# A change to a kernel

A Trainium2 kernel in Tile for eight cores. Each change is traced through the code before it is run; then its result is given, and at the end why.

## The inputs

From the reference program:

~~~python
kernel_name = 'mk_prb_d1_jaxref_r8_33c943'
~~~

The reference program's inputs, by name, type and shape, before any split over the cores:

~~~text
L0_attn_hidden_states: bfloat16 [16, 512, 128]
L0_attn_Wq: bfloat16 [128, 128]
L0_attn_bq: bfloat16 [128]
L0_attn_Wk: bfloat16 [32, 128]
L0_attn_bk: bfloat16 [32]
L0_attn_Wv: bfloat16 [32, 128]
L0_attn_bv: bfloat16 [32]
L0_attn_Wo: bfloat16 [128, 128]
L0_attn_bo: bfloat16 [128]
L0_ffn_w_gate: bfloat16 [352, 128]
L0_ffn_w_up: bfloat16 [352, 128]
L0_ffn_w_down: bfloat16 [128, 352]
~~~

## The kernel

This version passes the check below.

~~~python
import numpy as np
import ml_dtypes
import concourse.bass as bass
from concourse.libnrt import PhysicalAddress, get_dma_mask_from_physical, logical_to_physical_core_id
from concourse import mybir
DT = mybir.dt
F32, BF16, F16, U16, U32 = DT.float32, DT.bfloat16, DT.float16, DT.uint16, DT.uint32
A = mybir.AluOpType
AF = mybir.ActivationFunctionType
AX = mybir.AxisListType.X
SEQ, D, NB = 512, 128, 2
I, IB = 352, 22
EPS = 1e-5
SC = 1.0 / float(np.sqrt(8.0))
BETA = 2.0
DEN_LO = 1e-30
RAW_HI = 75.0 * float(np.sqrt(8.0))
ET = mybir.EngineType
def input_shard_spec():
    return {"L0_attn_hidden_states": (("core_a", "core_b", "hbm"), None, None)}
def _rope_table():
    inv = 1.0 / 10000.0 ** (np.arange(0, 8, 2, dtype=np.float32) / 8)
    pos = np.arange(SEQ, dtype=np.float32)
    ang = pos[:, None] * inv[None, :].astype(np.float32)
    s, c = np.sin(ang), np.cos(ang)
    t = np.concatenate([c, c, -s, s], -1).astype(np.float32)
    return np.ascontiguousarray(t.reshape(128, 4 * 16))
def kernel(tc, ins, outs):
    nc = tc.nc
    dve, act, pool, pe, sync = nc.vector, nc.scalar, nc.gpsimd, nc.tensor, nc.sync
    x_d = ins["L0_attn_hidden_states"]
    W = {k: ins["L0_attn_" + k] for k in ("Wq", "bq", "Wk", "bk", "Wv", "bv", "Wo", "bo")}
    wg_d, wu_d, wd_d = (ins["L0_ffn_w_" + k] for k in ("gate", "up", "down"))
    out_d = outs[0]
    ident_d = nc.inline_tensor(np.eye(128).astype(ml_dtypes.bfloat16), name="c_ident")
    rope_d = nc.inline_tensor(_rope_table(), name="c_rope")
    with (
        tc.tile_pool(name="const", bufs=1) as cp,
        tc.tile_pool(name="work", bufs=2) as wp,
        tc.tile_pool(name="psum", bufs=1, space=bass.MemoryType.PSUM) as pp,
    ):
        recv = cp.tile([128, 8, NB, 4, 128], BF16, name="recv")
        with tc.collective(replica_groups=[list(range(8))], shared_outs=[recv[:]], sems=3) as cc:
            if True:
                emit(tc, cc, cp, wp, pp, recv, nc, dve, act, pool, pe, sync, x_d, W, wg_d, wu_d, wd_d, out_d, ident_d, rope_d)
def emit(tc, cc, cp, wp, pp, recv, nc, dve, act, pool, pe, sync, x_d, W, wg_d, wu_d, wd_d, out_d, ident_d, rope_d):
    def side(shape, dt, name):
        return pp.tile(shape, dt, name=name, tag="side", bufs=2)
    def sring(name, shape=(128, 1024), dt=F32):
        return pp.tile(list(shape), dt, name=name, tag="S", bufs=2)
    ident = cp.tile([128, 128], BF16, name="ident")
    rope = cp.tile([128, 4, 16], F32, name="rope")
    xb = [cp.tile([128, 4, 128], BF16, name=f"xb{b}") for b in range(NB)]
    wq_sb = cp.tile([128, 128], BF16, name="wq_sb")
    wkv_sb = cp.tile([64, 128], BF16, name="wkv_sb")
    wo_sb = cp.tile([128, 128], BF16, name="wo_sb")
    b4 = cp.tile([4, 192], BF16, name="b4")
    bq4 = cp.tile([4, 128], BF16, name="bq4")
    bo1 = cp.tile([1, 128], BF16, name="bo1")
    wgu_sb = cp.tile([88, 8, 128], BF16, name="wgu_sb")
    wd_sb = cp.tile([128, I], BF16, name="wd_sb")
    def ld_x(b):
        sync.dma_start(out=xb[b][:], in_=x_d[b, :, :].rearrange("(p j) d -> p j d", j=4))
    def row4(v):
        return v[:].rearrange("(p n) -> p n", p=1).to_broadcast([4, v.shape[0]])
    warm = cp.tile([128, 1], F32, name="warm")
    dve.memset(warm[:], 0.0)
    act.activation(warm[:], warm[:], AF.Exp)
    ld_x(0)
    sync.dma_start(out=ident[:], in_=ident_d[:, :])
    sync.dma_start(out=wq_sb[:], in_=W["Wq"][:, :])
    sync.dma_start(out=wkv_sb[0:32, :], in_=W["Wk"][:, :])
    sync.dma_start(out=wkv_sb[32:64, :], in_=W["Wv"][:, :])
    sync.dma_start(out=rope[:], in_=rope_d[:, :].rearrange("p (j c) -> p j c", j=4))
    sync.dma_start(out=bq4[:], in_=row4(W["bq"]))
    sync.dma_start(out=b4[:, 128:160], in_=row4(W["bk"]))
    sync.dma_start(out=b4[:, 160:192], in_=row4(W["bv"]))
    sync.dma_start(out=wgu_sb[:, 0:4, :], in_=wg_d[:, :].rearrange("(c p) k -> p c k", p=88))
    sync.dma_start(out=wgu_sb[:, 4:8, :], in_=wu_d[:, :].rearrange("(c p) k -> p c k", p=88))
    ld_x(1)
    sync.dma_start(out=wd_sb[:], in_=wd_d[:, :])
    sync.dma_start(out=wo_sb[:], in_=W["Wo"][:, :])
    sync.dma_start(out=bo1[:], in_=W["bo"][:].rearrange("(p n) -> p n", p=1))
    mhalf = cp.tile([128, 4], F32, name="mhalf")
    cmat = cp.tile([128, 128], F32, name="cmat")
    ones = cp.tile([128, 128], BF16, name="ones")
    ones_f = cp.tile([128, 128], F32, name="ones_f")
    ident16 = cp.tile([128, 128], F16, name="ident16")
    ident4 = cp.tile([128, 128], F32, name="ident4")
    ones_pad = cp.tile([128, 56], BF16, name="ones_pad")
    q_pad = [cp.tile([128, 4, 16, 32], BF16, name=f"q_pad{b}") for b in range(NB)]
    k_pad = [cp.tile([128, 4, 4, 32], BF16, name=f"k_pad{b}") for b in range(NB)]
    vpad = [cp.tile([128, 4, 4, 56], BF16, name=f"vpad{b}") for b in range(NB)]
    def zero(eng, t, pat):
        eng.memset(t.rearrange(pat).bitcast(F32), 0.0)
    pool.memset(mhalf[:], -0.5)
    zero(dve, q_pad[0][:], "p j h d -> p (j h d)")
    dve.memset(cmat[:], BETA / (8.0 * SEQ))
    zero(pool, k_pad[0][:], "p j g d -> p (j g d)")
    zero(pool, vpad[0][:], "p j g d -> p (j g d)")
    pool.memset(k_pad[0][:, :, :, 8:9], 1.0)
    def late_consts():
        zero(pool, q_pad[1][:], "p j h d -> p (j h d)")
        zero(pool, k_pad[1][:], "p j g d -> p (j g d)")
        zero(pool, vpad[1][:], "p j g d -> p (j g d)")
        pool.memset(k_pad[1][:, :, :, 8:9], 1.0)
    wqkvT = cp.tile([128, 192], BF16, name="wqkvT")
    def centre(w, n, nm):
        acc = cp.tile([128, 1], F32, name=f"cacc_{nm}")
        junk = wp.tile([128, 128], BF16, name="cjunk")
        act.activation(junk[0:n, :], w[:], AF.Copy, scale=-1.0 / D, accum_out=acc[0:n, :])
        act.activation(w[:], w[:], AF.Identity, bias=acc[0:n, :])
    woT = cp.tile([128, 128], BF16, name="woT")
    def prep_wo():
        ps = side([128, 128], BF16, "wops")
        pe.transpose(ps[:], wo_sb[:], ident[:])
        dve.tensor_copy(woT[:], ps[:])
    brow4 = cp.tile([4, 4, 192], BF16, name="brow4")
    def prep_bias():
        act.copy(
            b4[:, 0:128].rearrange("p (h g d) -> p g h d", g=4, h=4), bq4[:].rearrange("p (g h d) -> p g h d", g=4, h=4)
        )
        for j in range(4):
            act.activation(brow4[:, j, :], b4[:], AF.Copy, scale=ident4[0:4, j : j + 1])
    wguT = cp.tile([128, 2, 352], F16, name="wguT")
    wdT = cp.tile([128, 3, 128], BF16, name="wdT")
    def grid_v(a, shape, nm):
        v = wp.tile(shape, F32, name=f"v_{nm}", tag="wv", bufs=3)
        dve.tensor_scalar(v[:].bitcast(U32), a.bitcast(U32), 0x7F800000, 0x00400000, A.bitwise_and, A.bitwise_or)
        dve.tensor_scalar(v[:], v[:], 1.5, float(2**22), A.max, A.mult)
        return v
    def grid_q(a, v):
        pool.tensor_tensor(a, a, v[:], A.add)
        pool.tensor_tensor(a, a, v[:], A.subtract)
    def wscale(src, shape_b, nm, mulfin):
        bm = wp.tile(shape_b, F32, name=f"bm_{nm}", tag="wbm")
        dve.tensor_reduce(bm[:], src, AX, A.max, apply_absolute_value=True)
        s = wp.tile(shape_b, F32, name=f"s_{nm}", tag="wsc")
        dve.tensor_scalar(s[:], bm[:], 1.0 / 6.0, 1e-12, A.mult, A.max)
        r = wp.tile(shape_b, F32, name=f"r_{nm}", tag="wr")
        dve.reciprocal(r[:], s[:])
        dve.tensor_scalar(r[:], r[:], 1.0 - 2.0**-21, None, A.mult)
        if mulfin != 1.0:
            dve.tensor_scalar(s[:], s[:], mulfin, None, A.mult)
        return s, r
    wq16, wst = {}, {}
    def w_scale(w):
        if w == "d":
            src, n, nb = wd_sb[:].rearrange("p (b i) -> p b i", i=16), 128, IB
        else:
            src, n, nb = wgu_sb[:, 4 * w : 4 * w + 4, :].rearrange("p c (b i) -> p (c b) i", i=16), 88, 32
        s, r = wscale(src, [n, nb], f"w{w}", 0.5 if w == "d" else 1.0)
        a = wp.tile([n, nb, 16], F32, name="wa", tag="wa", bufs=3)
        pool.tensor_tensor(a[:], src, r[:].unsqueeze(2).to_broadcast([n, nb, 16]), A.mult)
        wst[w] = (a, s, n, nb)
    def w_v(w):
        a, s, n, nb = wst[w]
        v = grid_v(a[:], [n, nb, 16], f"w{w}")
        grid_q(a[:], v)
        if w == "d":
            wq = wp.tile([128, 352], BF16, name="wdq", tag="wdq")
            o = wq[:].rearrange("p (i b) -> p b i", b=IB)
        else:
            wq = wp.tile([88, 4, 128], F16, name="wq16", tag="wq16")
            o = wq[:].rearrange("p c (b i) -> p (c b) i", i=16)
        pool.tensor_tensor(o, a[:], s[:].unsqueeze(2).to_broadcast([n, nb, 16]), A.mult)
        wq16[w] = wq
    def w_tr(w):
        ps = side([128, 352], F16, "wgps")
        for c in range(4):
            pe.transpose(ps[:, 88 * c : 88 * c + 88], wq16[w][:, c, :], ident16[0:88, 0:88])
        dve.tensor_copy(wguT[:, w, :].rearrange("p (i b) -> p i b", b=IB), ps[:].rearrange("p (b i) -> p i b", i=16))
    def wd_tr():
        ps = side([128, 3, 128], BF16, "wdps")
        for c, n in enumerate((128, 128, 96)):
            pe.transpose(ps[0:n, c, :], wq16["d"][:, 128 * c : 128 * c + n], ident[:])
        dve.tensor_copy(wdT[:, 0:2, :], ps[:, 0:2, :])
        dve.tensor_copy(wdT[0:96, 2, :], ps[0:96, 2, :])
    st = [dict() for _ in range(NB)]
    def front(b, fast):
        S = st[b]
        xps = side([128, 512], BF16, "xps")
        for j in range(4):
            pe.transpose(xps[:, 128 * j : 128 * j + 128], xb[b][:, j, :], ident[:])
        stats = wp.tile([128, 4, 6], F32, name="stats")
        mv = cp.tile([128, 4, 2], F32, name=f"mv{b}")
        for j in range(4):
            dve.bn_stats(stats[:, j, :], xb[b][:, j, :])
        for j in range(4):
            dve.bn_aggr(mv[:, j, :], stats[:, j, :])
        ve = wp.tile([128, 4], F32, name="ve")
        dve.tensor_scalar(ve[:], mv[:, :, 1], EPS, None, A.add)
        rstd = cp.tile([128, 4], F32, name=f"rstd{b}")
        pool.tensor_tensor(rstd[:], ve[:], mhalf[:], A.pow)
        sd = wp.tile([128, 4], BF16, name="sd")
        pool.tensor_tensor(sd[:], ve[:], rstd[:], A.mult)
        rp = wp.tile([128, 4, 16], F32, name="rp")
        pool.tensor_tensor(rp[:], rope[:], rstd[:].unsqueeze(2).to_broadcast([128, 4, 16]), A.mult)
        S.update(mv=mv, rstd=rstd)
        if fast:
            dve.tensor_copy(ident4[:], ident[:])
            centre(wq_sb, 128, "q")
        xT = wp.tile([128, 512], BF16, name="xT")
        (act.copy if fast else dve.tensor_copy)(xT[:], xps[:])
        if fast:
            centre(wkv_sb, 64, "kv")
            ps = side([128, 192], BF16, "wps")
            pe.transpose(ps[:, 0:128], wq_sb[:], ident[:])
            pe.transpose(ps[:, 128:192], wkv_sb[:], ident[0:64, 0:64])
            act.copy(
                wqkvT[:, 0:128].rearrange("p (h g d) -> p g h d", g=4, h=4),
                ps[:, 0:128].rearrange("p (g h d) -> p g h d", g=4, h=4),
            )
            act.copy(wqkvT[:, 128:192], ps[:, 128:192])
            prep_bias()
            xcentre(b)
            xq_a(b)
            pool.tensor_copy(ident16[:], ident[:])
            late_consts()
        yield
        yield
        yield
        yield
        sps = side([4, 128], BF16, "sps4")
        pe.transpose(sps[:], sd[:], ident[:])
        sdT = wp.tile([4, 128], BF16, name="sdT")
        (act.copy if fast else dve.tensor_copy)(sdT[:], sps[:])
        yield
        yield
        if fast:
            t = sring("qkvps", (128, 4, 256))
            parts = [(t, 0, 4)]
        else:
            parts = [(None, 0, 2), (None, 2, 2)]
        t1 = wp.tile([128, 4, 20, 8], BF16, name="t1")
        t2 = wp.tile([128, 4, 20, 8], BF16, name="t2")
        for t, j0, nj in parts:
            if t is None:
                t = side([128, 2, 256], F32, "qkvps1")
            for j in range(nj):
                pe.matmul(
                    t[:, j, 0:192], xT[:, 128 * (j0 + j) : 128 * (j0 + j) + 128], wqkvT[:], start=(j % 2 == 0),
                    stop=False, skip_group_check=True,
                )
            for j in range(nj):
                pe.matmul(
                    t[:, j, 0:192], sdT[:], brow4[:, j0 + j, :], start=False, stop=(j % 2 == 1), skip_group_check=True
                )
            js = slice(j0, j0 + nj)
            qk = t[:, :, 0:160].rearrange("p j (h d) -> p j h d", d=8)
            for lo, hi in ((16, 20), (0, 16)) if fast else ((0, 20),):
                n = hi - lo
                dve.tensor_tensor(
                    t1[:, js, lo:hi, :], qk[:, :, lo:hi, :], rp[:, js, 0:8].unsqueeze(2).to_broadcast([128, nj, n, 8]),
                    A.mult,
                )
                for o in range(2):
                    dve.tensor_tensor(
                        t2[:, js, lo:hi, 4 * o : 4 * o + 4], qk[:, :, lo:hi, 1 - o :: 2],
                        rp[:, js, 8 + 4 * o : 12 + 4 * o].unsqueeze(2).to_broadcast([128, nj, n, 4]), A.mult,
                    )
                if fast and lo:
                    k_add(b, t1, t2, dve)
            if fast:
                for j in range(4):
                    act.activation(
                        vpad[b][:, j, :, 24:32], t[:, j, 160:192].rearrange("p (g d) -> p g d", d=8), AF.Copy,
                        scale=rstd[:, j : j + 1],
                    )
            else:
                dve.tensor_tensor(
                    vpad[b][:, js, :, 24:32], t[:, :, 160:192].rearrange("p j (g d) -> p j g d", d=8),
                    rstd[:, js].unsqueeze(2).unsqueeze(2).to_broadcast([128, nj, 4, 8]), A.mult,
                )
            yield
            yield
            yield
        if not fast:
            k_add(b, t1, t2, dve)
        dve.tensor_tensor(q_pad[b][:, :, :, 0:8], t1[:, :, 0:16, :], t2[:, :, 0:16, :], A.add)
        yield
        yield
        yield
        ss = wp.tile([128, 4, 20], F32, name="ss")
        kps = side([128, 4], F32, "kps")
        kr = wp.tile([128, 4], F32, name="kr")
        dve.tensor_reduce(ss[:, :, 16:20], k_pad[b][:, :, :, 0:8], AX, A.add, apply_absolute_value=True)
        for j in range(4):
            pe.matmul(kps[:], cmat[:], ss[:, j, 16:20], start=(j == 0), stop=(j == 3))
        kT = cp.tile([128, 512], BF16, name=f"kT{b}")
        qT = cp.tile([128, 4, 512], BF16, name=f"qT{b}")
        kq = side([128, 512], BF16, "kTps")
        for j in range(4):
            pe.transpose(kq[:, 128 * j : 128 * j + 128], k_pad[b][:, j, :, :], ident[:])
        (act.copy if fast else dve.tensor_copy)(kT[:], kq[:])
        dve.tensor_reduce(ss[:, :, 0:16], q_pad[b][:, :, :, 0:8], AX, A.add, apply_absolute_value=True)
        dve.tensor_scalar(kr[:], kps[:], -1.0, None, A.mult)
        dve.tensor_tensor(
            q_pad[b][:, :, :, 8].rearrange("p j (h g) -> p j h g", g=4),
            ss[:, :, 0:16].rearrange("p j (h g) -> p j h g", g=4),
            kr[:].unsqueeze(1).unsqueeze(1).to_broadcast([128, 4, 4, 4]),
            A.mult,
        )
        S.update(kT=kT, qT=qT)
        yield
        yield
        yield
        for h in range(4):
            q_tr(b, h, act.copy if fast and h % 2 else dve.tensor_copy)
            yield
            yield
    def k_add(b, t1, t2, eng):
        eng.tensor_tensor(k_pad[b][:, :, :, 0:8], t1[:, :, 16:20, :], t2[:, :, 16:20, :], A.add)
    def q_tr(b, h, cpy):
        qT = st[b]["qT"]
        ps = side([128, 512], BF16, "qTps")
        for j in range(4):
            pe.transpose(
                ps[:, 128 * j : 128 * j + 128], q_pad[b][:, j, 4 * h : 4 * h + 4, :], ident[:]
            )
        cpy(qT[:, h, :], ps[:])
    def mk_units(b):
        u = [(0, (h,), 0, 512) for h in range(4)]
        if b == 0:
            return u + [(j, (h,), 0, 512) for j in range(1, 4) for h in range(4)]
        for lo in (0, 256):
            u += [(j, (2 * hp, 2 * hp + 1), lo, 256) for j in range(1, 4) for hp in range(2)]
        return u
    units = [mk_units(b) for b in range(NB)]
    NSPEC = 7
    def s_mm(b, n, g, o):
        S = st[b]
        j, hs, lo, w = units[b][n]
        r = S["qT"][32 * g : 32 * g + 32, hs[0] : hs[0] + len(hs), lo : lo + w]
        pe.matmul(
            o, S["kT"][32 * g : 32 * g + 32, 128 * j : 128 * j + 128], r, start=True, stop=True, tile_position=(32 * g, 0)
        )
    def pv(b, n, g, P):
        j, hs, lo, w = units[b][n]
        half, gg = g // 2, g % 2
        bank = st[b]["XY"][half]
        nq, dq = (gg, 2 + gg) if half == 0 else (2 + gg, gg)
        last = n == len(units[b]) - 1
        for i, h in enumerate(hs):
            o = 24 - 8 * h
            for pos, wgt in ((nq, vpad[b][:, j, g, o : o + 32]), (dq, ones_pad[:, o : o + 32])):
                pe.matmul(
                    bank[32 * pos : 32 * pos + 32, lo : lo + w], wgt, P[:, i * w : i * w + w], start=(n == 0), stop=last,
                    skip_group_check=True, tile_position=(0, 32 * pos),
                )
    halves = [(b, n, half) for b in range(NB) for n in range(len(units[b])) for half in range(2)]
    def attention():
        pend = []
        def flush(k):
            for _ in range(min(k, len(pend))):
                b, n, half, P = pend.pop(0)
                if n == 0 and half == 0:
                    st[b]["XY"] = [pp.tile([128, 512], F32, name=f"{nm}{b}", tag=nm) for nm in "XY"]
                for gg in range(2):
                    pv(b, n, 2 * half + gg, P[:, 512 * gg : 512 * gg + 512])
        def s_half(k):
            b, n, half = halves[k]
            t = sring("sps")
            for gg in range(2):
                s_mm(b, n, 2 * half + gg, t[:, 512 * gg : 512 * gg + 512])
            return t
        cur = s_half(0)
        for k, (b, n, half) in enumerate(halves):
            P = wp.tile([128, 1024], BF16, name="P", tag="P", bufs=10)
            act.activation(P[:], cur[:], AF.Exp, scale=SC)
            pend.append((b, n, half, P))
            nxt = s_half(k + 1) if k + 1 < len(halves) else None
            while pend[0][0] != b:
                flush(1)
            late = b == 1 and n < 3
            if late:
                if len(pend) > 6:
                    flush(1)
            else:
                flush(max(0, min(2, len(pend) - 1)))
            cur = nxt
            if n == NSPEC - 1 and half == 1:
                flush(len(pend))
                repair(b, k + 1, cur)
            yield k
        flush(len(pend))
        yield len(halves)
    def check_high(b):
        S = st[b]
        sq = wp.tile([128, 4, 20, 8], BF16, name="sq")
        pool.tensor_tensor(sq[:, :, 16:20, :], k_pad[b][:, :, :, 0:8], k_pad[b][:, :, :, 0:8], A.mult)
        pool.tensor_tensor(sq[:, :, 0:16, :], q_pad[b][:, :, :, 0:8], q_pad[b][:, :, :, 0:8], A.mult)
        yield
        s2 = wp.tile([128, 4, 20], F32, name="s2")
        dve.tensor_reduce(s2[:], sq[:], AX, A.add)
        km = wp.tile([128, 4], F32, name="km")
        dve.tensor_reduce(km[:], s2[:, :, 16:20].rearrange("p j g -> p g j"), AX, A.max)
        yield
        ps = side([128, 128], F32, "kmps")
        pe.transpose(ps[0:4, :], km[:], ident4[:])
        kx = wp.tile([4, 4], F32, name="kx")
        dve.tensor_reduce(kx[:, 0:1], ps[0:4, :], AX, A.max)
        dve.tensor_scalar(kx[:], ident4[0:4, 0:4], kx[:, 0:1], None, A.mult)
        yield
        ps2 = side([128, 4], F32, "kmps2")
        pe.matmul(ps2[:], ones_f[0:4, :], kx[:], start=True, stop=True)
        k2 = wp.tile([128, 4], F32, name="k2")
        dve.tensor_scalar(k2[:], ps2[:], 1.02, None, A.mult)
        u2 = wp.tile([128, 4, 16], F32, name="u2")
        dve.tensor_tensor(
            u2[:].rearrange("p j (h g) -> p j h g", g=4),
            s2[:, :, 0:16].rearrange("p j (h g) -> p j h g", g=4),
            k2[:].unsqueeze(1).unsqueeze(1).to_broadcast([128, 4, 4, 4]),
            A.mult,
        )
        c2 = wp.tile([128, 4, 16], F32, name="c2")
        dve.tensor_scalar(c2[:], q_pad[b][:, :, :, 8], -1.0, RAW_HI, A.mult, A.add)
        dve.tensor_tensor(c2[:], c2[:], c2[:], A.mult)
        dve.tensor_tensor(u2[:], u2[:], c2[:], A.is_gt)
        fl = cp.tile([128, 2], F32, name=f"fl{b}")
        dve.tensor_reduce(fl[:, 0:1], u2[:].rearrange("p j h -> p (j h)"), AX, A.max)
        S["fl"] = fl
        yield
    def check_low(b):
        S = st[b]
        mn = wp.tile([128, 1], F32, name="mn")
        dve.tensor_reduce(mn[64:128, :], S["XY"][0][64:128, :], AX, A.min)
        dve.tensor_reduce(mn[0:64, :], S["XY"][1][0:64, :], AX, A.min)
        dve.tensor_scalar(S["fl"][:, 1:2], mn[:], DEN_LO, None, A.is_lt)
    def check_flag(b):
        S = st[b]
        ps = side([1, 2], F32, "flps")
        pe.matmul(ps[:], ones_f[:, 0:1], S["fl"][:], start=True, stop=True)
        m = wp.tile([1, 1], F32, name="flm")
        dve.tensor_reduce(m[:], ps[:], AX, A.max)
        fi = cp.tile([1, 1], DT.int32, name=f"fi{b}")
        dve.tensor_scalar(fi[:], m[:], 1.0, None, A.min)
        S["fi"] = fi
    def repair(b, k, cur):
        S = st[b]
        r = nc.values_load(S["fi"][0:1, 0:1], engines=(ET.PE, ET.Activation, ET.DVE), min_val=0, max_val=1)
        with tc.If(r != 0):
            mx = wp.tile([128, 4, 16], F32, name="mx", bufs=1)
            for j in range(4):
                for h in range(4):
                    for g in range(4):
                        ps = side([128, 512], F32, "mxps")
                        pe.matmul(
                            ps[:], S["qT"][32 * g : 32 * g + 8, h, 128 * j : 128 * j + 128],
                            S["kT"][32 * g : 32 * g + 8, :], start=True, stop=True, tile_position=(32 * g, 0),
                        )
                        dve.tensor_reduce(mx[:, j, 4 * h + g : 4 * h + g + 1], ps[:], AX, A.max)
            dve.tensor_scalar(q_pad[b][:, :, :, 8], mx[:], -1.0, None, A.mult)
            for h in range(4):
                q_tr(b, h, dve.tensor_copy)
            for n in range(NSPEC):
                for g in range(4):
                    ps = side([128, 512], F32, "redo")
                    s_mm(b, n, g, ps[:])
                    P = wp.tile([128, 512], BF16, name="Pr")
                    act.activation(P[:], ps[:], AF.Exp, scale=SC)
                    pv(b, n, g, P[:])
            bb, n, half = halves[k]
            for gg in range(2):
                s_mm(bb, n, 2 * half + gg, cur[:, 512 * gg : 512 * gg + 512])
    def evacuate(b, lo, w):
        S = st[b]
        X, Y = S["XY"]
        sl = slice(lo, lo + w)
        den = wp.tile([128, w], F32, name="den", tag=f"den{w}")
        num = wp.tile([128, w], F32, name="num", tag=f"num{w}")
        dve.tensor_copy(den[0:64, :], X[64:128, sl])
        dve.tensor_copy(num[0:64, :], X[0:64, sl])
        dve.tensor_copy(den[64:128, :], Y[0:64, sl])
        dve.tensor_copy(num[64:128, :], Y[64:128, sl])
        return den, num
    def ctx(b, lo, w, dn, eng):
        S = st[b]
        den, num = dn
        cT = wp.tile([128, w], BF16, name="cT", tag=f"cT{w}")
        for o in range(0, w, 128):
            dve.reciprocal(den[:, o : o + 128], den[:, o : o + 128])
            eng.tensor_tensor(cT[:, o : o + 128], num[:, o : o + 128], den[:, o : o + 128], A.mult)
        S[f"cT{lo}"] = cT
    def grid16(a, shape, nm):
        v = wp.tile(shape, F16, name=f"v16_{nm}", tag=f"v16_{nm}")
        dve.tensor_scalar(v[:].bitcast(U16), a.bitcast(U16), 0x7C00, 0x0200, A.bitwise_and, A.bitwise_or)
        dve.tensor_scalar(v[:], v[:], 1.5, 512.0, A.max, A.mult)
        t = wp.tile(shape, F16, name=f"t16_{nm}", tag=f"t16_{nm}")
        dve.tensor_tensor(t[:], a, v[:], A.add)
        dve.tensor_tensor(t[:], t[:], v[:], A.subtract)
        return t
    def xcentre(b):
        S = st[b]
        xc = wp.tile([128, 4, 128], F32, name="xc")
        for j in range(4):
            dve.tensor_scalar(xc[:, j, :], xb[b][:, j, :], S["mv"][:, j, 0:1], None, A.subtract)
        x4 = xc[:].rearrange("p j (b i) -> p j b i", i=16)
        bm = wp.tile([128, 4, 8], F32, name="xbm")
        dve.tensor_reduce(bm[:], x4, AX, A.max, apply_absolute_value=True)
        S.update(x4=x4, bm=bm)
    def xq_a(b):
        S = st[b]
        rstd, x4, bm = S["rstd"], S["x4"], S["bm"]
        rb = rstd[:].unsqueeze(2).to_broadcast([128, 4, 8])
        s = wp.tile([128, 4, 8], F32, name="xs")
        pool.tensor_tensor(s[:], bm[:], rb, A.mult)
        dve.tensor_scalar(s[:], s[:], 1.0 / 6.0, 1e-12, A.mult, A.max)
        r = wp.tile([128, 4, 8], F32, name="xr")
        dve.reciprocal(r[:], s[:])
        pool.tensor_tensor(r[:], r[:], rb, A.mult)
        a = wp.tile([128, 4, 8, 16], F32, name="xa")
        pool.tensor_tensor(a[:], x4, r[:].unsqueeze(3).to_broadcast([128, 4, 8, 16]), A.mult)
        S.update(xa=a, xs=s)
    def xq_v(b):
        S = st[b]
        a, s = S["xa"], S["xs"]
        v = grid_v(a[:], [128, 4, 8, 16], "x")
        grid_q(a[:], v)
        xq = wp.tile([128, 4, 8, 16], F16, name="xq")
        pool.tensor_tensor(xq[:], a[:], s[:].unsqueeze(3).to_broadcast([128, 4, 8, 16]), A.mult)
        S["xq"] = xq
    def xq_tr(b):
        S = st[b]
        ps = side([128, 512], F16, "xqps")
        for j in range(4):
            pe.transpose(ps[:, 128 * j : 128 * j + 128], S["xq"][:, j, :, :].rearrange("p b i -> p (b i)"), ident16[:])
        xqT = wp.tile([128, 512], F16, name="xqT")
        dve.tensor_copy(xqT[:], ps[:])
        S["xqT"] = xqT
    def gate_up(b, j):
        S = st[b]
        if j == 0:
            S["h2"] = wp.tile([128, 4, 352], F32, name="h2")
        gp, up = (side([128, 352], F32, nm) for nm in ("gps", "ups"))
        for w, t in ((0, gp), (1, up)):
            pe.matmul(t[:], S["xqT"][:, 128 * j : 128 * j + 128], wguT[:, w, :], start=True, stop=True)
        th = wp.tile([128, 352], F32, name="th")
        act.activation(th[:], gp[:], AF.Tanh, scale=0.5)
        dve.scalar_tensor_tensor(th[:], th[:], 1.0, gp[:], A.add, A.mult)
        dve.tensor_tensor(S["h2"][:, j, :], th[:], up[:], A.mult)
    def h_scale(b, j0, nj):
        S = st[b]
        h2 = S["h2"][:, j0 : j0 + nj, :]
        if j0 == 0:
            S["hq"] = wp.tile([128, 4, 352], BF16, name="hq")
        bm = wp.tile([128, nj, IB], F32, name="hbm")
        dve.tensor_reduce(bm[:], h2.rearrange("p j (i b) -> p j b i", b=IB), AX, A.max, apply_absolute_value=True)
        s = wp.tile([128, nj, IB], F32, name="hs")
        dve.tensor_scalar(s[:], bm[:], 1.0 / 6.0, 2e-12, A.mult, A.max)
        r = wp.tile([128, nj, IB], F32, name="hr")
        dve.reciprocal(r[:], s[:])
        a = wp.tile([128, nj, 352], F16, name="ha")
        pool.tensor_tensor(
            a[:].rearrange("p j (i b) -> p j i b", b=IB),
            h2.rearrange("p j (i b) -> p j i b", b=IB),
            r[:].unsqueeze(2).to_broadcast([128, nj, 16, IB]),
            A.mult,
        )
        sb = wp.tile([128, nj, IB], BF16, name="hsb")
        dve.tensor_copy(sb[:], s[:])
        S[f"ha{j0}"] = (a, sb)
    def h_v(b, j0, nj):
        S = st[b]
        a, sb = S[f"ha{j0}"]
        q = grid16(a[:], [128, nj, 352], "h")
        pool.tensor_tensor(
            S["hq"][:, j0 : j0 + nj, :].rearrange("p j (i b) -> p j i b", b=IB),
            q[:].rearrange("p j (i b) -> p j i b", b=IB),
            sb[:].unsqueeze(2).to_broadcast([128, nj, 16, IB]),
            A.mult,
        )
    def hq_tr(b, c):
        S = st[b]
        if c == 0:
            S["hqT"] = wp.tile([128, 3, 512], BF16, name="hqT")
        n = (128, 128, 96)[c]
        ps = side([128, 512], BF16, "hqps")
        for j in range(4):
            pe.transpose(ps[0:n, 128 * j : 128 * j + 128], S["hq"][:, j, 128 * c : 128 * c + n], ident[:])
        dve.tensor_copy(S["hqT"][0:n, c, :], ps[0:n, :])
    out_sb = [cp.tile([128, 4, 128], BF16, name=f"out_sb{b}") for b in range(NB)]
    def final_base(b, js):
        S = st[b]
        ps = side([128, 4, 128], F32, "fps")
        for j in js:
            mm = lambda l, r, s=False: pe.matmul(ps[:, j, :], l, r, start=s, stop=False, skip_group_check=True)
            mm(ident[:], xb[b][:, j, :], j == js[0])
            mm(ones[0:1, :], bo1[:])
            for c, n in enumerate((128, 128, 96)):
                mm(S["hqT"][0:n, c, 128 * j : 128 * j + 128], wdT[0:n, c, :])
        return ps
    def final_wo(b, js, ps, cpy):
        cT = st[b][f"cT{128 * js[0]}"]
        for i, j in enumerate(js):
            pe.matmul(
                ps[:, j, :], cT[:, 128 * i : 128 * i + 128], woT[:], start=False, stop=(j == js[-1]), skip_group_check=True
            )
        cpy(out_sb[b][:, js[0] : js[-1] + 1, :], ps[:, js[0] : js[-1] + 1, :])
    def send(b, js, sem):
        jl, jh = js[0], js[-1] + 1
        for arm in tc.SwitchCoreId([ET.Pool], n=256):
            rank = arm.logical % 8
            dst = logical_to_physical_core_id(arm.logical - rank, arm.node_id_4)
            to = PhysicalAddress.from_phys(dst, node_id=arm.node_id_4)
            mask = get_dma_mask_from_physical(arm.pa.phys, dst)
            cc.remote_dma(
                recv[:, rank, b, jl:jh, :], out_sb[b][:, jl:jh, :], remote_sem=cc.sems[sem], pid=to.pnc,
                routing_id=to.rid, dma_engine_mask=mask,
            )
            if rank == 0:
                total = 0
                for r in range(8):
                    src = logical_to_physical_core_id(arm.logical + r, arm.node_id_4)
                    total += bin(get_dma_mask_from_physical(src, dst)).count("1")
                cc.wait_inc(cc.sems[sem], total, acquire=[recv[:, :, b, jl:jh, :]])
    pid = sync.partition_id()
    def store(b, js):
        jl, jh = js[0], js[-1] + 1
        dst = out_d[:, :, :].rearrange("(r b) (p j) d -> b p r j d", b=NB, j=4)[b]
        with tc.If(pid == 0):
            for r in (0, 4):
                sync.dma_start(
                    out=dst[:, r : r + 4, jl:jh, :].rearrange("p r j d -> p r (j d)"),
                    in_=recv[:, r : r + 4, b, jl:jh, :].rearrange("p r j d -> p r (j d)"),
                )
    def chain_ffn():
        xq_v(0)
        w_scale(0)
        yield 1
        w_scale(1)
        yield 4
        w_v(0)
        xq_tr(0)
        yield 2
        w_v(1)
        yield 5
        w_tr(0)
        yield 5
        w_tr(1)
        yield 1
        for j in range(4):
            gate_up(0, j)
            yield 2
            if j == 1:
                h_scale(0, 0, 2)
        h_v(0, 0, 2)
        h_scale(0, 2, 2)
        yield 1
        xcentre(1)
        yield 2
        h_v(0, 2, 2)
        xq_a(1)
        yield 3
        xq_v(1)
        w_scale("d")
        for c in range(3):
            yield 1
            hq_tr(0, c)
        yield 1
        w_v("d")
        xq_tr(1)
        yield 2
        for j in range(4):
            gate_up(1, j)
            yield 2
            if j == 1:
                h_scale(1, 0, 2)
                wd_tr()
        h_v(1, 0, 2)
        h_scale(1, 2, 2)
        yield 3
        h_v(1, 2, 2)
    def chain_b():
        yield
        yield from check_high(0)
        yield from front(1, False)
        prep_wo()
        yield
        yield from check_high(1)
    def steps(gen):
        for v in gen:
            for _ in range(v or 1):
                yield
    with tc.manual_schedule():
        for _ in front(0, True):
            pass
    tc.no_sync_barrier()
    dve.memset(ones_f[:], 1.0)
    dve.memset(ones[:], 1.0)
    dve.memset(ones_pad[:], 0.0)
    dve.memset(ones_pad[:, 24:32], 1.0)
    with tc.manual_schedule(engines={ET.PE, ET.Activation}):
        chains = [steps(chain_b()), steps(chain_ffn())]
        A_js, B_js = [0, 1], [2, 3]
        dn = {}
        for k in attention():
            if k in (9, 41):
                check_low(k // 32)
            if k in (11, 43):
                check_flag(k // 32)
            if k == 33:
                dn[0] = evacuate(0, 0, 512)
            if k == 36:
                ctx(0, 0, 512, dn[0], pool)
            if k == 46:
                fin0 = final_base(0, range(4))
            if k == 47:
                final_wo(0, range(4), fin0, dve.tensor_copy)
                send(0, range(4), 0)
                store(0, range(4))
            if k == 54:
                dn[1] = evacuate(1, 0, 256)
                ctx(1, 0, 256, dn[1], dve)
            if k == 53:
                for c in range(3):
                    hq_tr(1, c)
            if k == 57:
                finA = final_base(1, A_js)
            if k == 59:
                final_wo(1, A_js, finA, dve.tensor_copy)
                send(1, A_js, 1)
                store(1, A_js)
            if k == 61:
                finB = final_base(1, B_js)
            for c in chains:
                next(c, None)
        for c in chains:
            for _ in c:
                pass
        dn[2] = evacuate(1, 256, 256)
        ctx(1, 256, 256, dn[2], dve)
        final_wo(1, B_js, finB, act.copy)
        send(1, B_js, 2)
        store(1, B_js)
~~~

## The check

Each version is built for the chip and then run in the instruction-level simulator with its race detector on. The run must end, and the outputs must be finite and agree with the reference within bounds. A version can fail by a data race, a semaphore race, a deadlock, NaN or inf, wrong values, a read of memory that it has not written, or a refusal by the build. The simulator fills memory that was never written with NaN and refuses most reads of bytes that still belong to an earlier tile. Tile gives a tile its slot at its first write; tiles of one tag take their slots in the order in which the code first writes them, while other ready work may be reordered; a deadlock over slots is found when the kernel is built. The race detector takes semaphore waits and drains, with what follows from them, as order. Queue order serves between TensorE's matmuls and transposes, except in the row-tile case below; on another engine it does not order a compute instruction's write after an earlier compute instruction's read, whatever the distance. It also counts as data races, when nothing orders them, two engines on one PSUM bank and 32-partition quadrant, reads included; two matmuls from different row tiles of one tiling mode into one bank and quadrant; and two Pool instructions in which different Q7 cores both read or both write the same 16 partitions, the cores being counted from each operand's start partition. A wait on an engine's compute instruction covers its earlier compute instructions. Most reads of SBUF or PSUM bytes last written under another tensor's name are refused, padding included.

## Change 1, to the kernel above

~~~diff
--- before.py
+++ after.py
@@ -89,21 +89,23 @@
     ident4 = cp.tile([128, 128], F32, name="ident4")
     ones_pad = cp.tile([128, 56], BF16, name="ones_pad")
     q_pad = [cp.tile([128, 4, 16, 32], BF16, name=f"q_pad{b}") for b in range(NB)]
-    k_pad = [cp.tile([128, 4, 4, 32], BF16, name=f"k_pad{b}") for b in range(NB)]
+    k_pad = [cp.tile([128, 4, 2, 4, 32], BF16, name=f"k_pad{b}") for b in range(NB)]
     vpad = [cp.tile([128, 4, 4, 56], BF16, name=f"vpad{b}") for b in range(NB)]
     def zero(eng, t, pat):
         eng.memset(t.rearrange(pat).bitcast(F32), 0.0)
     pool.memset(mhalf[:], -0.5)
     zero(dve, q_pad[0][:], "p j h d -> p (j h d)")
     dve.memset(cmat[:], BETA / (8.0 * SEQ))
-    zero(pool, k_pad[0][:], "p j g d -> p (j g d)")
+    zero(pool, k_pad[0][:], "p j r g d -> p (j r g d)")
     zero(pool, vpad[0][:], "p j g d -> p (j g d)")
-    pool.memset(k_pad[0][:, :, :, 8:9], 1.0)
+    for r in range(2):
+        pool.memset(k_pad[0][:, :, r, r::2, 8:9], 1.0)
     def late_consts():
         zero(pool, q_pad[1][:], "p j h d -> p (j h d)")
-        zero(pool, k_pad[1][:], "p j g d -> p (j g d)")
+        zero(pool, k_pad[1][:], "p j r g d -> p (j r g d)")
         zero(pool, vpad[1][:], "p j g d -> p (j g d)")
-        pool.memset(k_pad[1][:, :, :, 8:9], 1.0)
+        for r in range(2):
+            pool.memset(k_pad[1][:, :, r, r::2, 8:9], 1.0)
     wqkvT = cp.tile([128, 192], BF16, name="wqkvT")
     def centre(w, n, nm):
         acc = cp.tile([128, 1], F32, name=f"cacc_{nm}")
@@ -113,7 +115,11 @@
     woT = cp.tile([128, 128], BF16, name="woT")
     def prep_wo():
         ps = side([128, 128], BF16, "wops")
-        pe.transpose(ps[:], wo_sb[:], ident[:])
+        wop = wp.tile([128, 128], BF16, name="wop")
+        dve.tensor_copy(
+            wop[:].rearrange("p (r a c) -> p a r c", r=2, a=2), wo_sb[:].rearrange("p (a r c) -> p a r c", r=2, a=2)
+        )
+        pe.transpose(ps[:], wop[:], ident[:])
         dve.tensor_copy(woT[:], ps[:])
     brow4 = cp.tile([4, 4, 192], BF16, name="brow4")
     def prep_bias():
@@ -177,6 +183,7 @@
         dve.tensor_copy(wdT[:, 0:2, :], ps[:, 0:2, :])
         dve.tensor_copy(wdT[0:96, 2, :], ps[0:96, 2, :])
     st = [dict() for _ in range(NB)]
+    now = [0]
     def front(b, fast):
         S = st[b]
         xps = side([128, 512], BF16, "xps")
@@ -284,15 +291,20 @@
         ss = wp.tile([128, 4, 20], F32, name="ss")
         kps = side([128, 4], F32, "kps")
         kr = wp.tile([128, 4], F32, name="kr")
-        dve.tensor_reduce(ss[:, :, 16:20], k_pad[b][:, :, :, 0:8], AX, A.add, apply_absolute_value=True)
+        for r in range(2):
+            dve.tensor_reduce(
+                ss[:, :, 16 + r : 20 : 2], k_pad[b][:, :, r, r::2, 0:8], AX, A.add, apply_absolute_value=True
+            )
         for j in range(4):
             pe.matmul(kps[:], cmat[:], ss[:, j, 16:20], start=(j == 0), stop=(j == 3))
-        kT = cp.tile([128, 512], BF16, name=f"kT{b}")
+        kT = cp.tile([128, 2, 512], BF16, name=f"kT{b}")
         qT = cp.tile([128, 4, 512], BF16, name=f"qT{b}")
-        kq = side([128, 512], BF16, "kTps")
-        for j in range(4):
-            pe.transpose(kq[:, 128 * j : 128 * j + 128], k_pad[b][:, j, :, :], ident[:])
-        (act.copy if fast else dve.tensor_copy)(kT[:], kq[:])
+        for r in range(2):
+            kq = side([128, 512], BF16, "kTps")
+            for j in range(4):
+                pe.transpose(kq[:, 128 * j : 128 * j + 128], k_pad[b][:, j, r, :, :], ident[:])
+            (act.copy if fast else dve.tensor_copy)(kT[:, r, :], kq[:])
+            yield
         dve.tensor_reduce(ss[:, :, 0:16], q_pad[b][:, :, :, 0:8], AX, A.add, apply_absolute_value=True)
         dve.tensor_scalar(kr[:], kps[:], -1.0, None, A.mult)
         dve.tensor_tensor(
@@ -310,7 +322,10 @@
             yield
             yield
     def k_add(b, t1, t2, eng):
-        eng.tensor_tensor(k_pad[b][:, :, :, 0:8], t1[:, :, 16:20, :], t2[:, :, 16:20, :], A.add)
+        for r in range(2):
+            eng.tensor_tensor(
+                k_pad[b][:, :, r, r::2, 0:8], t1[:, :, 16 + r : 20 : 2, :], t2[:, :, 16 + r : 20 : 2, :], A.add
+            )
     def q_tr(b, h, cpy):
         qT = st[b]["qT"]
         ps = side([128, 512], BF16, "qTps")
@@ -331,13 +346,14 @@
     def s_mm(b, n, g, o):
         S = st[b]
         j, hs, lo, w = units[b][n]
-        r = S["qT"][32 * g : 32 * g + 32, hs[0] : hs[0] + len(hs), lo : lo + w]
+        p0 = 64 * (g // 2)
+        r = S["qT"][p0 : p0 + 64, hs[0] : hs[0] + len(hs), lo : lo + w]
         pe.matmul(
-            o, S["kT"][32 * g : 32 * g + 32, 128 * j : 128 * j + 128], r, start=True, stop=True, tile_position=(32 * g, 0)
+            o, S["kT"][p0 : p0 + 64, g % 2, 128 * j : 128 * j + 128], r, start=True, stop=True, tile_position=(p0, 0)
         )
     def pv(b, n, g, P):
         j, hs, lo, w = units[b][n]
-        half, gg = g // 2, g % 2
+        half, gg = g % 2, g // 2
         bank = st[b]["XY"][half]
         nq, dq = (gg, 2 + gg) if half == 0 else (2 + gg, gg)
         last = n == len(units[b]) - 1
@@ -357,12 +373,12 @@
                 if n == 0 and half == 0:
                     st[b]["XY"] = [pp.tile([128, 512], F32, name=f"{nm}{b}", tag=nm) for nm in "XY"]
                 for gg in range(2):
-                    pv(b, n, 2 * half + gg, P[:, 512 * gg : 512 * gg + 512])
+                    pv(b, n, 2 * gg + half, P[:, 512 * gg : 512 * gg + 512])
         def s_half(k):
             b, n, half = halves[k]
             t = sring("sps")
             for gg in range(2):
-                s_mm(b, n, 2 * half + gg, t[:, 512 * gg : 512 * gg + 512])
+                s_mm(b, n, 2 * gg + half, t[:, 512 * gg : 512 * gg + 512])
             return t
         cur = s_half(0)
         for k, (b, n, half) in enumerate(halves):
@@ -388,7 +404,9 @@
     def check_high(b):
         S = st[b]
         sq = wp.tile([128, 4, 20, 8], BF16, name="sq")
-        pool.tensor_tensor(sq[:, :, 16:20, :], k_pad[b][:, :, :, 0:8], k_pad[b][:, :, :, 0:8], A.mult)
+        for r in range(2):
+            kk = k_pad[b][:, :, r, r::2, 0:8]
+            pool.tensor_tensor(sq[:, :, 16 + r : 20 : 2, :], kk, kk, A.mult)
         pool.tensor_tensor(sq[:, :, 0:16, :], q_pad[b][:, :, :, 0:8], q_pad[b][:, :, :, 0:8], A.mult)
         yield
         s2 = wp.tile([128, 4, 20], F32, name="s2")
@@ -447,7 +465,7 @@
                         ps = side([128, 512], F32, "mxps")
                         pe.matmul(
                             ps[:], S["qT"][32 * g : 32 * g + 8, h, 128 * j : 128 * j + 128],
-                            S["kT"][32 * g : 32 * g + 8, :], start=True, stop=True, tile_position=(32 * g, 0),
+                            S["kT"][32 * g : 32 * g + 8, g % 2, :], start=True, stop=True, tile_position=(32 * g, 0),
                         )
                         dve.tensor_reduce(mx[:, j, 4 * h + g : 4 * h + g + 1], ps[:], AX, A.max)
             dve.tensor_scalar(q_pad[b][:, :, :, 8], mx[:], -1.0, None, A.mult)
@@ -462,7 +480,7 @@
                     pv(b, n, g, P[:])
             bb, n, half = halves[k]
             for gg in range(2):
-                s_mm(bb, n, 2 * half + gg, cur[:, 512 * gg : 512 * gg + 512])
+                s_mm(bb, n, 2 * gg + half, cur[:, 512 * gg : 512 * gg + 512])
     def evacuate(b, lo, w):
         S = st[b]
         X, Y = S["XY"]
@@ -532,13 +550,19 @@
         S = st[b]
         if j == 0:
             S["h2"] = wp.tile([128, 4, 352], F32, name="h2")
-        gp, up = (side([128, 352], F32, nm) for nm in ("gps", "ups"))
-        for w, t in ((0, gp), (1, up)):
-            pe.matmul(t[:], S["xqT"][:, 128 * j : 128 * j + 128], wguT[:, w, :], start=True, stop=True)
+        if now[0] in (12, 44):
+            yield
+        gp = side([128, 352], F32, "gps")
+        xT = S["xqT"][:, 128 * j : 128 * j + 128]
+        pe.matmul(gp[:], xT, wguT[:, 0, :], start=True, stop=True)
+        yield
         th = wp.tile([128, 352], F32, name="th")
         act.activation(th[:], gp[:], AF.Tanh, scale=0.5)
+        up = side([128, 352], F32, "ups")
+        pe.matmul(up[:], xT, wguT[:, 1, :], start=True, stop=True)
         dve.scalar_tensor_tensor(th[:], th[:], 1.0, gp[:], A.add, A.mult)
         dve.tensor_tensor(S["h2"][:, j, :], th[:], up[:], A.mult)
+        yield
     def h_scale(b, j0, nj):
         S = st[b]
         h2 = S["h2"][:, j0 : j0 + nj, :]
@@ -640,8 +664,7 @@
         w_tr(1)
         yield 1
         for j in range(4):
-            gate_up(0, j)
-            yield 2
+            yield from gate_up(0, j)
             if j == 1:
                 h_scale(0, 0, 2)
         h_v(0, 0, 2)
@@ -662,8 +685,7 @@
         xq_tr(1)
         yield 2
         for j in range(4):
-            gate_up(1, j)
-            yield 2
+            yield from gate_up(1, j)
             if j == 1:
                 h_scale(1, 0, 2)
                 wd_tr()
@@ -712,9 +734,8 @@
             if k == 54:
                 dn[1] = evacuate(1, 0, 256)
                 ctx(1, 0, 256, dn[1], dve)
-            if k == 53:
-                for c in range(3):
-                    hq_tr(1, c)
+            if k in (51, 53, 55):
+                hq_tr(1, (k - 51) // 2)
             if k == 57:
                 finA = final_base(1, A_js)
             if k == 59:
@@ -723,6 +744,7 @@
                 store(1, A_js)
             if k == 61:
                 finB = final_base(1, B_js)
+            now[0] = k
             for c in chains:
                 next(c, None)
         for c in chains:
~~~

### Trace

1. The hunks in order.
- `k_pad`: [128,4,4,32] becomes [128,4,2,4,32], with its zero fills and its 1.0 column split over r.
- `prep_wo`: new work tile `wop`, a DVE permuting copy before the transpose.
- `now = [0]`: Python state.
- `front`: split |k| reduce; `kT` becomes [128,2,512]; two `kTps` side tiles, each followed by a yield.
- `k_add`: split over r.
- `s_mm`: 64-row operands, tile_position (p0,0). `pv`: half and gg swapped. `flush`, `s_half`, `repair`: 2*gg+half.
- `check_high`: split `sq`. Repair maximum: `kT` indexed by g%2.
- `gate_up`: a generator; `gps` and `ups` in different steps; called by `yield from`.
- `hq_tr(1,c)`: at k = 51, 53, 55. `now[0] = k` before the chains.

2. `k_pad` bytes and operands. `zero(pool, k_pad[0][:], "p j r g d -> p (j r g d)")` covers 4*2*4*32 = 1024 bf16, or 512 fp32 words, so every byte is written. `r::2` on size 4 gives {0,2} and {1,3}. `16 + r : 20 : 2` gives {16,18} and {17,19}, so counts match: [128,4,2,8] in `k_add` and the `sq` multiplies, [128,4,2] in the reduce output. All operands start at partition 0 and have at most three free dimensions. Each `k_add` half reads group pairs matching its destination. The Pool memsets cover 128 partitions from 0, so each core stays on its own 16. Closed.

3. Score values. `kT[:, r, :]` has row 32g+d from copy r, nonzero only where g%2 == r. For g=1: p0=0, rows 0..63, copy 1; rows 0..31 are zero and rows 32..63 hold group 1 with the 1.0 at d=8. The `qT` rows 0..31 meet zeros. Are those `qT` rows always finite and written? `q_pad` is zeroed whole, elements 0..8 are filled, and the transpose writes all 128 partitions. Zero times finite adds nothing. For g=2: p0=64, copy 0, rows 64..95 live. For g=3, copy 1, rows 96..127 live. The score equals the old one.

4. Row tiles and banks. `s_half` sends gg=0 to g=half (p0=0) in columns 0..511, one 2 KiB bank, and gg=1 to g=2+half (p0=64) in the next bank. The Trainium skill's PSUM page says different row tiles may not share a bank at the same time; here each S bank always takes the same row tile. In `repair` the rewrite of `cur` uses the same `2 * gg + half` split, so the second unread write into a bank is from the same row tile, and TensorE queue order serves. `redo` and `mxps` tiles are each read by ACT or DVE before their slot returns, so there the order goes through a wait. Closed.

5. `pv` and output order. With half=g%2 and gg=g//2: X gets g0 at numerator 0 and denominator 2, g2 at 1 and 3; Y gets g1 at numerator 2 and denominator 0, g3 at 3 and 1. Each bank × quadrant has one writer group, and at n=0 one head only, so one `start` each. P columns 512*gg belong to 2*gg+half in both `s_half` and `flush`. `evacuate` pairs X[64:128] with X[0:64] and Y[0:64] with Y[64:128], so denominators match. cT blocks are g0, g2, g1, g3. `wop` position 2r+a takes `wo_sb` block 2a+r: 0, 2, 1, 3. The same order. `check_low` reads the same denominator ranges.

6. Step counting for chain_b: `check_high(0)` runs at k=1..4, `front(1)` starts at 5, `sps4` at 9, qkv parts at 11 and 14, adds at 17, `kps` and first `kTps` at 20, second at 21, `kr` at 22, `q_tr` at 25, 27, 29, 31, `prep_wo` at 33, `check_high(1)` at 34..37. Is `qT` late? `s_half(32)` is emitted at k=31, before that chain step, and needs only head 0 (step 25) and `kT` (20, 21). Head 3 is first read by `s_half(38)`, emitted at k=37, after step 31. `fl1` from 37 precedes `check_low` at 41; `woT` from 33 precedes k=47. In time.

7. Step counting for chain_ffn: `w_tr(1)` at 17; gate_up(0,j) gates at 18, 20, 22, 24 and ups at 19, 21, 23, 25; `xq_tr(1)` at 36; gate_up(1,j) gates at 38, 40, 42. Step 44 yields by `if now[0] in (12, 44)`, then j=3 has its gate at 45 and up at 46. `h_v(1,2,2)` falls at 50. `hq_tr(1,0)` at the top of 51 reads `hq` after it; 53 and 55 follow, before `finA` at 57. `wd_tr` is at 42, before `final_base(0)` at 46.

8. Could a side tile stay live across `repair` (k=13 and 45)? At 13 no gate tile exists yet. Up for j=2 is consumed at 43, `flps` at 43, step 44 allocates nothing, and j=3 starts after the repair of iteration 45. None straddles.

9. Side-slot cycles, two slots. At 20/21 the first writes are `kps`, `kTps0`, `gps`, `kTps1`, `ups`. Suppose `gps` or `kTps1` needs the slot of `kps`: its release is `kr`, which depends only on the `kps` matmuls. DVE is not in `engines={ET.PE, ET.Activation}`, so it may run ahead of the unready kT copy. Suppose `kTps1` or `ups` needs that of `gps`: its release is the `scalar_tensor_tensor`, which needs only tanh; ACT holds exp(21) before it, and that input was emitted at iteration 20 before `gps`. No up matmul is in the loop.
At 45/46 the order is `gps`, `fps`, `ups`: `fps` stays until 47, while `ups` takes the slot of `gps` after tanh and the DVE read. In `front(0)`, all queues in order, `kr` sits behind only DVE work that needs no later transpose, and the `kT` copies are on ACT. No cycle.

10. Remaining items. PSUM stays at 2*2 + 2 + 1 + 1 = 8 banks. SBUF grows by 2 KiB for `k_pad`, 2 KiB for `kT`, 512 bytes for `wop`, small. `wop` is fully written by one DVE copy before the transpose, from the DMA-loaded `wo_sb`. In `gate_up` each DVE instruction has one PSUM tensor input. The repair maximum uses copy g%2, the live one, for rows 32g..32g+7.

11. Weighing. No fault was found. The riskiest new access is the side ring with `gps` held across a step while `kps` or `fps` is live; it closes because `dve.scalar_tensor_tensor(th[:], th[:], 1.0, gp[:], ...)` frees `gps` without needing `up`. The remaining doubt is how the builder orders DVE around slot waits. Forecast: the version passes.

Verdict before the run: it passes the check (chance of passing: 86 in 100).

### Result

The version passed the check.

## Why change 1 passed

A near version deadlocked:

~~~text
concourse.bass_interp.DeadlockException: Deadlock detected!
Tile mxps_1606 (needed by I-1604, BassTileConditionalBlock from kernel.py::459) is waiting for a slot of tag 'side' of pool 'psum' (bufs=2); only 1 of that tag's slots is held (by gps_1569), but this control-flow block can't start until as many are free as its body uses.
If the tiles on a line above must be live at the same time, raise bufs= for their tag or give some of them another tag.
Core 0, ins I-2018, InstActivation from kernel.py::557 deadlocked waiting for instruction I-1604, BassTileConditionalBlock from kernel.py::459 to start in instruction I-2018
[cut]
~~~

From that version to this one:

~~~diff
--- before.py
+++ after.py
@@ -184,4 +184,5 @@
         dve.tensor_copy(wdT[0:96, 2, :], ps[0:96, 2, :])
     st = [dict() for _ in range(NB)]
+    now = [0]
     def front(b, fast):
         S = st[b]
@@ -550,4 +551,6 @@
         if j == 0:
             S["h2"] = wp.tile([128, 4, 352], F32, name="h2")
+        if now[0] in (12, 44):
+            yield
         gp = side([128, 352], F32, "gps")
         xT = S["xqT"][:, 128 * j : 128 * j + 128]
@@ -742,4 +745,5 @@
             if k == 61:
                 finB = final_base(1, B_js)
+            now[0] = k
             for c in chains:
                 next(c, None)
~~~

The split `gate_up` could most easily have broken at `repair`. It issues the gate matmul in one step and emits the tanh that starts freeing `gps` in the next.

The near version's message states the deciding rule: the block "can't start until as many are free as its body uses". Of `side`'s two slots, `gps_1569` holds one. The activation I-2018 in turn waits for block I-1604 to start.

The code ties this to batch 1, j=3, the only gate whose tanh falls on the far side of a `repair`. Counting chain steps, that gate would be issued at step 44. `repair(1, ...)` follows inside iteration 45, before `yield k`, and the tanh comes at step 45. `tc.manual_schedule(engines={ET.PE, ET.Activation})` keeps the tanh behind the block, so the two wait on each other.

In this version `now[0] = k` runs before the chains, and `if now[0] in (12, 44): yield` moves that gate to step 45 and its tanh to 46, both after the block. The previous gate's tanh is emitted at 43. At the other repair, k=13, no gate exists yet: batch 0 starts at 18, so the 12 entry is never met.

The original `gate_up` emitted gate, up, tanh and both DVE reads in one step, so no gate crossed `repair`.

On a chip. No chip run of this version is shown, and a pass in the simulator leaves that open.

The trace in hindsight. Step 8 decided it: "j=3 starts after the repair of iteration 45" is exactly what the added yield secures, and recounting the steps gives gates at 38, 40, 42 and 45.

Step 4 is too wide in "each S bank always takes the same row tile". `qkvps` also uses tag `S`, with the 128-row `xT` and 4-row `sdT` operands; its reads, not a common row tile, precede the slot's reuse by the scores.

The slot cycles of step 9 rested partly on DVE being free to run ahead; the pass settles that doubt for build and simulator. The layout, group order and bank sums of steps 2 to 7 and 10 recount correctly.

To carry over. When a producer and the reader that frees its PSUM slot are split over generator steps, count which steps enclose a `tc.If` whose body uses the same tag. If its releasing instruction is ordered after the block, and the body uses no tile that already holds a slot of the tag, such a tile may stay live across it only where as many slots of the tag are left free as the body uses.
